# A change to a kernel

A Trainium2 kernel in raw Bass. Each change is traced through the code before it is run; then its result is given, and at the end why.

## The inputs

From the reference program:

~~~python
kernel_name = 'mk_xattn_ffn_d2_seqx_r8_3f48c3'
~~~

The reference program's inputs, by name, type and shape:

~~~text
x: float32 [16, 64, 512]
ctx_4096: float32 [16, 64, 512]
L0_ffn_U1: float32 [512, 128]
L0_ffn_V1: float32 [128, 2752]
L0_ffn_U2: float32 [1376, 128]
L0_ffn_V2: float32 [128, 512]
L0_ffn_b1: float32 [2752]
L0_ffn_b2: float32 [512]
L1_xattn_Wq: float32 [1536, 512]
L1_xattn_Wk: float32 [384, 512]
L1_xattn_Wv: float32 [384, 512]
L1_xattn_Wo: float32 [512, 1536]
L1_ffn_gate_w: float32 [16, 512]
L1_ffn_bias: float32 [16]
L1_ffn_Wg: float32 [16, 256, 512]
L1_ffn_Wu: float32 [16, 256, 512]
L1_ffn_Wd: float32 [16, 512, 256]
L1_ffn_Sg: float32 [256, 512]
L1_ffn_Su: float32 [256, 512]
L1_ffn_Sd: float32 [512, 256]
~~~

## The kernel

This version passes the check below. Parts that the changes do not touch are left out, as marked.

~~~python
from contextlib import ExitStack
import concourse.bass as bass
from concourse import mybir
F32 = mybir.dt.float32
I32 = mybir.dt.int32
U32 = mybir.dt.uint32
ALU = mybir.AluOpType
ACT = mybir.ActivationFunctionType
AX_X = mybir.AxisListType.X
P = 128
QD = 32
B, S, D = 16, 64, 512
T = B * S
J = T // P
KC = D // P
DH = 8
RANK, INTER = 128, 1376
NF = -(-INTER // P)
LASTF = INTER - (NF - 1) * P
G, HG, HD = 4, 4, 96
NQT = G * 3
E, I, TOPK = 16, 256, 4
EW = (KC + I // P) * D
ENTRIES = 48
TILES = T * TOPK // P + E - 1
RING = 4
PIECES = EW // D
EARLY = 4
WARM = 12
EPS = 1e-5
SCALE = float(HD) ** -0.5
def build(nc, x_d, ctx_d, ctxT_d, cst_d, u1_d, v1_d, u2_d, v2_d, b1_d, b2_d,
          wq_d, wk_d, wv_d, wo_d, gw_d, gb_d, we_d, ws_d, free_d, out_d):
    slot_d = nc.dram_tensor("slot_rows", ((P + 1) * P, D), F32, kind="Internal").ap()
    quads_d = slot_d.rearrange("(c a j) (b e) -> c b j a e", a=4, j=QD, b=4)
    zrow_d = nc.dram_tensor("second_norm_rows", (2, P, D), F32, kind="Internal").ap()
    zquad_d = zrow_d.rearrange("n (a j) (b e) -> n b j a e", a=4, b=4)
    id_d = nc.dram_tensor("slots", (P, 2 * P), F32, kind="Internal").ap()
    with ExitStack() as stack:
        def sb(name, shape, dt=F32):
            return stack.enter_context(nc.sbuf_tensor(name, shape, dt))
        def sem(name):
            return stack.enter_context(nc.semaphore(name))
# ... lines 44 to 101 left out
        zgT = rq[:, 3072:3584].rearrange("p (n i) -> p n i", n=2)
        yrow = rq[:, 3584:4608].rearrange("p (n d) -> p n d", n=2)
        ylast = rq[:, 4608:5632].rearrange("p (n d) -> p n d", n=2)
        kvm = sb("kvm", [P, 2, P])
        zquad = sb("zquad", [P, D])
# ... lines 107 to 143 left out
        tf = sb("tf", [P, 8])
        tab = sb("tab", [6, ENTRIES], I32)
        head = sb("head", [P, 8], I32)
        ringi = sb("ringi", [P, E], I32)
        idrow = sb("idrow", [P, P, 2])
        ids = sb("ids", [P, P + 1], I32)
        wts = sb("wts", [P, P + 1])
        sidx = sb("sidx", [P, 4], I32)
        blank = rq[:, 7168:8192]
        ps = stack.enter_context(nc.psum_tensor("ps", [P, 8, 512], F32))
# ... lines 154 to 208 left out
        s_pn = sem("probs_done")
        s_o = sem("pv_done")
        s_oc = sem("pv_copied")
        s_op = sem("o_projection_done")
        s_x3 = sem("x3_done")
        s_fill = sem("slot_rows_zeroed")
        s_zs = [sem(f"rows_placed{k}") for k in range(TOPK)]
        s_mk = sem("expert_mask_done")
        s_top = sem("first_token_sorted")
        s_front = sem("front_experts_ready")
        s_free = sem("free_column_done")
        s_sl = sem("slots_done")
        s_sc = [sem(f"ids_scattered{k}") for k in range(TOPK)]
        s_tabl = sem("load_table_done")
        s_tabc = sem("table_columns_done")
        s_tabt = sem("table_columns_transposed")
        s_tab = sem("tables_done")
        s_idl = sem("slot_tokens_loaded")
        s_idt = sem("slot_tokens_transposed")
        s_ids = sem("slot_tokens_ready")
        s_hg = sem("shared_gate_up_done")
        s_hraw = sem("shared_gate_up_kept")
        s_hsil = sem("shared_silu_done")
        s_hz = sem("shared_act_done")
        s_hd = sem("shared_down_done")
        s_x4 = sem("x4_done")
        s_wdma = [sem(f"expert_weights_dma{i}") for i in range(2)]
        s_w = sem("expert_weights_ready")
        s_giw = sem("pool_waits_passed")
        s_gx = [sem(f"rows_loaded{i}") for i in range(2)]
        s_txc = sem("rows_transposed")
        s_eg = sem("expert_gate_up_done")
        s_esil = sem("expert_silu_done")
        s_ez = sem("expert_act_done")
        s_tz = sem("act_transposed")
        s_tzc = sem("act_copied")
        s_ed = sem("expert_down_done")
        s_yc = sem("expert_rows_copied")
        s_si = sem("scatter_index_ready")
        s_ys = [sem(f"expert_rows_added{i}") for i in range(2)]
        s_out = sem("output_started")
        ctx_units = []
        for h in range(2):
            ctx_units += [("v", j, 0) for j in range(4 * h, 4 * h + 4)]
            ctx_units += [("k", t, h, 0) for t in range(3)]
        lat_units = []
        for h in range(2):
            lat_units.append([("v", j, 1) for j in range(4 * h, 4 * h + 2)] + [("k", t, h, 1) for t in range(3)]
                             + [("v", j, 1) for j in range(4 * h + 2, 4 * h + 4)])
        prog = []
        fill = list(ctx_units)
        def unit():
            return ("kv", fill.pop(0))
        prog += [("a_stat", 0), ("a_prep", 0), ("a_stat", 1), ("kv_half",), ("a_t", 0), unit(), ("a_prep", 1), unit(),
                 ("a_q", 0), ("a_stat", 2), ("a_kvs", 0), ("a_t", 1), ("a_prep", 2), unit(), ("a_q", 1), ("a_stat", 3)]
        for j in range(J):
            if j + 1 < J:
                prog.append(("a_kvs", j + 1))
            prog += [("a_out", j), ("x1", j)]
            if j + 2 < J:
                prog += [("a_t", j + 2), ("a_q", j + 2)]
            prog.append(unit())
            if j >= 2:
                prog.append(("ln_z", 1, j - 2))
            if j >= 1:
                prog.append(("ln_stat", 1, j - 1))
            if j + 4 < J:
                prog.append(("a_stat", j + 4))
            if j + 3 < J:
                prog.append(("a_prep", j + 3))
            if j >= 3:
                prog.append(("ln_t", 1, j - 3))
            if j == 3:
                prog.append(unit())
        prog += [("f_in", 0), ("ln_t", 1, J - 3)]
        for h in range(2):
            beside = {0: [(1, 6), (1, 7)], 1: [(2, j) for j in range(4)]}[h]
            for c in range(NF):
                prog.append(("f_gu", h, c))
                if h == 1 and c < 2:
                    prog += [("f_out", j) for j in ((1, 2), (3,))[c]]
                if (h, c) == (0, 1):
                    prog.append(unit())
                if c:
                    prog.append(("f_z", h, c - 1))
                i = c // 2
                if c % 2 == 0 and i < len(beside):
                    if beside[i] != (1, 6):
                        prog.append(("ln_stat", *beside[i]))
                if c % 2 == 1 and i < len(beside):
                    prog.append(("ln_z", *beside[i]))
                if h == 0 and c % 2 == 0 and 1 <= i <= len(beside):
                    prog.append(("ln_t", *beside[i - 1]))
                if h == 1 and c in (6, 8, 10):
                    prog.append(("ln_t", 2, c // 2 - 3))
            prog.append(unit() if h == 0 else ("kv", lat_units[0][0]))
            prog += [("f_z", h, NF - 1), ("f_oz", h)]
            if h == 1:
                prog.append(("kv", lat_units[0][1]))
            if h == 0:
                prog.append(("f_in", 1))
            for j in (range(1), range(4, 8))[h]:
                prog.append(("f_out", j))
        prog += [("ln_t", 2, 3), ("q", 0, 0)]
        for i, u in enumerate(lat_units[0][2:]):
            if i < 4:
                prog.append(("ln_stat", 2, 4 + i))
            prog.append(("kv", u))
            if i < 4:
                prog.append(("ln_z", 2, 4 + i))
            if i >= 2:
                prog.append(("ln_t", 2, 2 + i))
            if i in (1, 3, 4):
                prog.append(("q", 0, (i + 1) // 2 + i // 4))
        prog.append(("ln_t", 2, 7))
        NU = 2 * B
        tail_of = ((10, 1, "ln_z"), (11, 2, "ln_t"), (12, 1, "gate"), (13, 1, "place"))
        WAY = [((7, 0, "op0"), (9, 0, "op1"), (9, 1, "ln_stat")) + tail_of,
               ((7, 0, "op0"), (8, 0, "op1"), (9, 1, "ln_stat")) + tail_of,
               ((6, 0, "op0"), (7, 0, "op1"), (7, 1, "ln_stat"), (8, 1, "ln_z"), (9, 2, "ln_t"), (9, 1, "gate"),
                (10, 1, "place"))]
        def way(n, place):
            here = [(what, 3, j) if what[:3] == "ln_" else (what, j)
                    for j in range(J) for off, at, what in WAY[(j >= 4) + (j >= 5)]
                    if at == place and n == 4 * j + off + ((j, what) == (0, "place"))]
            prog.extend(sorted(here, key=lambda step: ("ln_z", "ln_stat").index(step[0]) if step[0] in ("ln_z", "ln_stat") else 2))
        BESIDE = {25: (0,), 28: (1,), 32: (2,)}
        since = len(prog)
        for n in range(NU + 1):
            if n < NU:
                prog.append(("s", n))
            prog += [("gate_v", step[1]) for step in prog[since:] if step[0] == "gate"]
            since = len(prog)
            if n == 14:
                prog.append(("gate_b", 0))
            if n < len(lat_units[1]):
                prog.append(("kv", lat_units[1][n]))
            for j in BESIDE.get(n, ()):
                prog.append(("sh_gu", j))
            if n < NU:
                prog.append(("pn", n))
            q, r = n // 8, n % 8
            if q < 3 and r % 2 == 0:
                prog.append(("q", q + 1, r // 2))
            way(n, 0)
            if 1 <= n <= NU:
                prog.append(("t", n - 1))
            way(n, 2)
            if 2 <= n <= NU + 1:
                prog.append(("pv", n - 2))
            way(n, 1)
            if n == 13:
                prog.append(("front",))
        prog += [("sh_gu", 3), ("pv", NU - 1), ("ln_t", 3, J - 2), ("op0", J - 1), ("gate", J - 2), ("gate_v", J - 2)]
        prog += [("sh_silu", a) for a in range(EARLY // 2)]
        prog += [("op1", J - 1), ("ln_stat", 3, J - 1), ("place", J - 2), ("sh_gu", 4), ("ln_z", 3, J - 1), ("sh_d", 0),
                 ("ln_t", 3, J - 1), ("sh_d", 1), ("gate", J - 1), ("gate_v", J - 1), ("sh_gu", 5), ("place", J - 1),
                 ("count",), ("route", 0), ("sh_gu", 6), ("route", 1), ("sh_d", 2), ("sh_d", 3), ("sh_gu", 7), ("tables",),
                 ("sh_d", 4), ("sh_d", 5), ("sh_d", 6), ("sh_d", 7)]
        def order(kinds):
            return {step: i for i, step in enumerate(p for p in prog if p[0] in kinds and p[:2] != ("ln_t", 2))}
        TRN = order(("a_t", "ln_t", "t", "gate", "front", "place", "count"))
        KVN = order(("kv",))
        LNN = order(("ln_z",))
        STN = order(("a_stat", "ln_stat"))
        block = stack.enter_context(nc.Block())
        def halves(unit):
            return slice(S * unit[-1], S * unit[-1] + S)
        def load_expert(sp, expert, at, landed):
            for c in range(PIECES):
                sp.dma_start(ering[:, bass.ds(at + c * D, D)],
                             we_d[bass.ds(expert, 1), :, c * D:(c + 1) * D].rearrange("a p n -> (a p) n")).then_inc(landed, 16)
        def load_block(eng, block_of, par, landed, parts=range(4)):
            for b in parts:
                eng.dma_start(xrow[b * QD:(b + 1) * QD, par, :].rearrange("p (a e) -> p a e", a=4),
                              quads_d[bass.ds(block_of, 1), b, :, :, :].rearrange("x j a e -> (x j) a e")).then_inc(landed, 16)
        def load_first_block(eng):
            for b in range(4):
                eng.dma_start(xrow[b * QD:(b + 1) * QD, 0, :].rearrange("p (a e) -> p a e", a=4),
                              quads_d[0, b, :, :, :]).then_inc(s_gx[0], 16)
        RANK_IN = (6, 2)
        EARLY_KV = len(ctx_units) + len(lat_units[0])
        def kv_bank(n):
            return ps[:, {12: 7, 13: 7, 14: 7, 15: 2}.get(n, 6 + n % 2 if n < EARLY_KV else 7), :]
        def shared_bank(i):
            return ps[:, (4 if i < J - 2 else 2) + i % 2, :]
        def shared_down(j):
            return ps[:, (6 if j < J - 2 else 0) + j % 2, :]
        @block.sync
        def _(sp):
            def load_wo(i):
                sp.dma_start(wo[:, 6 * i:6 * i + 6, :], wo_d.rearrange("p (m d) -> p m d", m=NQT)[:, 6 * i:6 * i + 6, :])\
                    .then_inc(s_wo[i], 16)
# ... lines 402 to 435 left out
            def turn_rows(j):
                sp.wait_ge(s_z, LNN[("ln_z", 2, j)] + 1)
                sp.dma_start(zrow_d[j % 2], zrow[:, LNN[("ln_z", 2, j)] % 2, :]).then_inc(s_zst[j % 2], 16)
                if j:
                    sp.wait_ge(s_zt2, j)
                sp.wait_ge(s_zst[j % 2], 16 * (j // 2 + 1))
                for b in range(4):
                    sp.dma_start(zquad[b * QD:(b + 1) * QD, :].rearrange("p (a e) -> p a e", a=4),
                                 zquad_d[j % 2, b, :, :, :]).then_inc(s_zld, 16)
# ... lines 445 to 458 left out
            sp.wait_ge(s_front, 1)
            front_of = [sp.value_load(fronti[0:1, i:i + 1], min_val=0, max_val=E - 1) for i in range(2)]
            sp.wait_ge(s_s, NU)
            for i in range(2):
# ... lines 463 to 469 left out
            sp.wait_ge(s_tab, 1)
            load_block(sp, sp.value_load(tab[0:1, 1:2], min_val=0, max_val=P), 1, s_gx[1], range(2))
            for j in range(J):
                sp.wait_ge(s_x4, j + 1)
                sp.dma_start(out_d[j * P:(j + 1) * P, :], xr[:, j, :]).then_inc(s_out, 16)
            sp.wait_ge(s_tabl, 1)
            loads = sp.value_load(head[0:1, 2:3], min_val=TOPK, max_val=E)
            with sp.Fori(2, loads) as o:
                expert = sp.value_load(tab[4:5, bass.ds(o, 1)], min_val=0, max_val=E - 1)
                free = sp.value_load(tab[5:6, bass.ds(o, 1)], min_val=0, max_val=TILES)
                at = sp.value_load(ringi[0:1, bass.ds(o, 1)], min_val=0, max_val=(RING - 1) * EW)
                sp.wait_ge(s_ed, free + 1)
                load_expert(sp, expert, at, s_wdma[1])
                sp.wait_ge(s_wdma[1], 16 * PIECES * o)
                sp.sem_inc(s_w, 1)
        @block.gpsimd
        def _(pool):
            def link(ins, n=[0]):
                n[0] += 1
                ins.then_inc(chain_p, 1)
                pool.wait_ge(chain_p, n[0])
# ... lines 491 to 495 left out
            stats = [0]
            def root(col):
                stats[0] += 1
                pool.wait_ge(s_stat, stats[0])
                link(pool.tensor_scalar(ve[:, col:col + 1], mv[:, col, 1:2], EPS, None, ALU.add))
                pool.tensor_tensor(rstd[:, col:col + 1], ve[:, col:col + 1], half[:, :], ALU.pow).then_inc(s_rstd, 1)
            def place_ids(j):
                for k in range(TOPK):
                    if j:
                        pool.wait_ge(s_sc[k], 16 * j)
                    pool.indirect_dma_start(
                        out=id_d.rearrange("a (b c) -> (a b) c", c=2),
                        out_offset=bass.IndirectOffsetOnAxis(ap=sloti[:, j, k:k + 1], axis=0),
                        in_=tokw[:, j, k, :], in_offset=None).then_inc(s_sc[k], 16)
            for step in prog:
                if step[0] == "a_stat":
# ... lines 512 to 514 left out
                    pool.wait_ge(s_ac, j + 1)
                    pool.tensor_tensor(xr[:, j, :], xr[:, j, :], sout, ALU.add).then_inc(s_x1, 1)
                elif step[0] == "ln_stat":
                    root(J * step[1] + step[2])
                    if step[1] == 3 and step[2] >= J - 2:
                        place_ids(step[2] - 2)
                elif step[0] == "ln_z" and step[1] == 1:
                    j = step[2]
                    if j == 0:
                        pool.wait_ge(s_ffw, 6 * 16)
                    pool.wait_ge(s_z, LNN[step] + 1)
                    pool.tensor_tensor(xr[:, j, :], xr[:, j, :], b2, ALU.add).then_inc(s_xb, 1)
                elif step[0] == "place":
                    j = step[1]
                    pool.wait_ge(s_sl, j + 1)
                    if j == 0:
                        pool.wait_ge(s_idz, 16)
                        pool.wait_ge(s_fill, 5 * 16)
                    pool.wait_ge(s_z, LNN[("ln_z", 3, j)] + 1)
                    for k in range(TOPK):
                        if j:
                            pool.wait_ge(s_zs[k], 16 * j)
                        pool.indirect_dma_start(
                            out=slot_d, out_offset=bass.IndirectOffsetOnAxis(ap=sloti[:, j, k:k + 1], axis=0),
                            in_=zrow[:, LNN[("ln_z", 3, j)] % 2, :], in_offset=None).then_inc(s_zs[k], 16)
                    if j < J - 4:
                        place_ids(j)
            place_ids(J - 2)
            place_ids(J - 1)
            for k in range(TOPK):
                pool.wait_ge(s_sc[k], 16 * J)
            pool.dma_start(idrow[:, :, :].rearrange("p a c -> p (a c)"), id_d).then_inc(s_idl, 16)
            pool.wait_ge(s_tabl, 1)
            pool.wait_ge(s_tab, 1)
            pool.wait_ge(s_ids, 1)
            pool.wait_ge(s_free, 1)
            pool.wait_ge(s_pad, 16)
            pool.wait_ge(s_out, 16 * J)
            def add_rows(i, par, before, last=False):
                col = pool.value_load(tab[0:1, bass.ds(i, 1)], min_val=0, max_val=P)
                index = sidx[:, 2 + par:3 + par] if last else sidx[:, par:par + 1]
                if last:
                    pool.tensor_copy(index, ids[:, bass.ds(col, 1)]).then_inc(s_si, 1)
                if not isinstance(i, int) or i >= 2:
                    pool.wait_ge(s_ys[par], i * 8 if par == 0 else i * 8 - 8)
                if not last:
                    pool.tensor_copy(index, ids[:, bass.ds(col, 1)]).then_inc(s_si, 1)
                if before is not None:
                    pool.wait_ge(s_ys[1 - par], before)
                pool.wait_ge(s_si, i + 1)
                pool.wait_ge(s_yc, i + 1)
                pool.sem_inc(s_giw, 1)
                pool.indirect_dma_start(out=out_d, in_=ylast[:, par, :] if last else yrow[:, par, :], in_offset=None,
                                        out_offset=bass.IndirectOffsetOnAxis(ap=index, axis=0),
                                        compute_op=ALU.add).then_inc(s_ys[par], 16)
            def rows_before(i):
                return pool.value_load(tab[3:4, bass.ds(i, 1)], min_val=16, max_val=8 * TILES + 16)
            tail = pool.value_load(head[0:1, 4:5], min_val=28, max_val=TILES - 3)
            for i in range(4):
                add_rows(i, i % 2, (None, 16, 16, 32)[i])
            with pool.Fori(4, tail, 2) as n:
                for i, par in ((n, 0), (n + 1, 1)):
                    add_rows(i, par, rows_before(i))
            for i in range(4):
                add_rows(tail + i, i % 2, rows_before(tail + i), i >= 2)
            pool.wait_ge(s_ys[0], 8 * tail + 32)
            pool.wait_ge(s_ys[1], 8 * tail + 32)
        @block.scalar
        def _(act):
            act.dma_start(ctxT[:, 0:2, 0:256], ctxT_d[:, 0:2, 0:256]).then_inc(s_ct0[0], 16)
            act.dma_start(wv[:, 0:2, :], wv_d.rearrange("p (k m) -> p k m", k=KC)[:, 0:2, :]).then_inc(s_wv[0], 16)
            act.dma_start(ctxT[:, 2:4, 0:256], ctxT_d[:, 2:4, 0:256]).then_inc(s_ct0[1], 16)
            act.dma_start(ctxT[:, :, 256:512], ctxT_d[:, :, 256:512]).then_inc(s_ct[1], 16)
            act.dma_start(wk, wk_d.rearrange("p (k m) -> p k m", k=KC)).then_inc(s_wk, 16)
            act.wait_ge(s_ms, 2)
            act.activation(ssum[:, 0, :], zero[:, 0:4], ACT.Exp)
            def copied(step, dst):
                n = TRN[step]
                act.wait_ge(s_tr, n + 1)
                act.copy(dst, ps[:, n % 2, :] if len(dst.shape) == 2 else
                         ps[:, n % 2, :].rearrange("p (k t) -> p k t", k=KC)).then_inc(s_trc, 1)
            for step in prog:
                kind = step[0]
                if kind == "a_prep":
                    j = step[1]
                    act.wait_ge(s_c[j], 16)
                    act.wait_ge(s_ncm, j + 1)
                    if j >= 2:
                        act.wait_ge(s_tr, TRN[("a_t", j - 2)] + 1)
                    act.activation(ek[:, j % 2, :].rearrange("p (c b i) -> p b c i", c=KC, b=4),
                                   crow[:, j, :].rearrange("p (b c i) -> p b c i", b=4, c=KC), ACT.Exp, bias=ncm[:, j:j + 1],
                                   accum_out=ksum[:, j:j + 1]).then_inc(s_ek, 1)
                elif kind == "a_q":
                    j = step[1]
                    act.wait_ge(s_x[j], 16)
                    act.wait_ge(s_nmr, j + 1)
                    if j >= 2:
                        act.wait_ge(s_a, j - 1)
                    act.activation(eq[:, j % 2, :], xr[:, j, :], ACT.Exp, bias=nmr[:, j:j + 1],
                                   scale=rstd[:, j:j + 1]).then_inc(s_eq, 1)
                elif kind == "a_t":
                    j = step[1]
                    if j >= 2:
                        act.wait_ge(s_kvs, j - 1)
                    copied(step, ekT[:, j % 2, :])
                elif kind == "ln_t" and step[1] != 2:
                    copied(step, zT[:, :, step[2] * P:(step[2] + 1) * P])
                elif kind == "kv":
# ... lines 623 to 655 left out
                elif kind == "q":
                    _, q, g = step
                    if q == 1 and g == 0:
                        act.wait_ge(s_fill, 5 * 16)
                    act.wait_ge(s_q, 4 * q + g + 1)
# ... lines 661 to 663 left out
                elif kind == "s":
# ... lines 665 to 668 left out
                    for u in range(4):
                        e = act.activation(prob[:, n % 2, u, :], ps[:, 2 + n % 2, u * P:(u + 1) * P], ACT.Exp,
                                           bias=snm[:, n % 4, u:u + 1], scale=SCALE,
                                           accum_out=ssum[:, n % 4, u:u + 1])
                    e.then_inc(s_p, 1)
# ... lines 674 to 678 left out
                elif kind == "gate":
# ... lines 680 to 682 left out
                    if j:
                        act.wait_ge(s_mk, j)
                    act.activation(gsc[:, 0, :], ps[:, n % 2, 0:E], ACT.Exp, scale=-1.0).then_inc(s_trc, 1)
                elif kind in ("front", "place", "count"):
                    n = TRN[step]
                    act.wait_ge(s_tr, n + 1)
# ... lines 689 to 711 left out
                elif kind == "tables":
                    act.wait_ge(s_tabt, 1)
                    act.copy(tab[:, :], ps[0:6, 1, 0:ENTRIES]).then_inc(s_tab, 1)
            def z_copy(i, par):
                act.wait_ge(s_tz, i + 1)
                act.copy(zgT[:, par, :], ps[:, 2 + par, 0:I]).then_inc(s_tzc, 1)
            def silu(i, par):
                act.wait_ge(s_eg, i + 1)
                act.activation(sg[:, par, :], ps[:, 4 + par, 0:I], ACT.Silu).then_inc(s_esil, 1)
            def x_load(i, par):
                block_of = act.value_load(tab[0:1, bass.ds(i, 1)], min_val=0, max_val=P)
                act.wait_ge(s_txc, i - 1)
                load_block(act, block_of, par, s_gx[par])
            act.wait_ge(s_tab, 1)
            for k in range(TOPK):
                act.wait_ge(s_zs[k], 16 * J)
            load_block(act, act.value_load(tab[0:1, 1:2], min_val=0, max_val=P), 1, s_gx[1], range(2, 4))
            act.wait_ge(s_tabl, 1)
            tail = act.value_load(head[0:1, 4:5], min_val=28, max_val=TILES - 3)
            def act_step(i, par, more=True):
                z_copy(i - 1, 1 - par)
                if more:
                    x_load(i + 3, 1 - par)
                silu(i, par)
            x_load(2, 0)
            silu(0, 0)
            x_load(3, 1)
            silu(1, 1)
            z_copy(0, 0)
            x_load(4, 0)
            silu(2, 0)
            z_copy(1, 1)
            x_load(5, 1)
            act.wait_ge(s_idt, 1)
            act.copy(wts[:, 0:P], ps[:, 0, P:2 * P])
            act.copy(ids[:, 0:P], ps[:, 0, 0:P]).then_inc(s_ids, 1)
            act_step(3, 1)
            with act.Fori(4, tail, 2) as n:
                act_step(n, 0)
                act_step(n + 1, 1)
            act_step(tail, 0)
            act_step(tail + 1, 1, more=False)
            act_step(tail + 2, 0, more=False)
            z_copy(tail + 2, 0)
            silu(tail + 3, 1)
            z_copy(tail + 3, 1)
        @block.vector
        def _(dve):
            count = [0]
            def link(ins):
                count[0] += 1
                ins.then_inc(chain_v, 1)
                dve.wait_ge(chain_v, count[0])
            def probs(n):
                dve.wait_ge(s_p, n + 1)
                link(dve.reciprocal(srs[:, n % 4, :], ssum[:, n % 4, :]))
                dve.tensor_tensor(prob[:, n % 2, :, :], prob[:, n % 2, :, :],
                                  srs[:, n % 4, :].rearrange("p (u a) -> p u a", a=1).to_broadcast((P, 4, P)),
                                  ALU.mult).then_inc(s_pn, 1)
            def pick(row, j, to):
                link(dve.tensor_tensor(ohs[:, :, :], onehot[:, j, :, :],
                                       row.rearrange("p (a e) -> p a e", a=1).to_broadcast((P, TOPK, E)), ALU.mult))
                link(dve.tensor_reduce(to, ohs[:, :, :], AX_X, ALU.add))
            nt, used, endT, startT, ordi, ordx, skip, one, tmp = (tb[:, i, :] for i in range(1, 10))
            hit = tt[:, 0:E]
            ue = tt[:, E:2 * E]
            eu = tt[:, 2 * E:3 * E]
            def chosen(to, row, op, key, values):
                link(dve.scalar_tensor_tensor(hit, row, key, values, op, ALU.mult))
                return dve.tensor_reduce(to, hit, AX_X, ALU.add)
            def route_loads():
                dve.wait_ge(s_trc, TRN[("count",)] + 1)
                g8 = tt[:, 0:E * 8].rearrange("p (e m) -> p e m", m=8)
                link(dve.tensor_tensor(g8, nE.rearrange("p (e a) -> p e a", a=1).to_broadcast((P, E, 8)),
                                       m128.rearrange("p (a m) -> p a m", a=1).to_broadcast((P, E, 8)), ALU.is_gt))
                link(dve.tensor_reduce(nt, g8, AX_X, ALU.add))
                link(dve.tensor_scalar(used, nt, 0.0, None, ALU.is_gt))
                link(dve.tensor_tensor_scan(ordi, one, used, 0.0, ALU.mult, ALU.add))
                link(dve.tensor_tensor(ordx, ordi, used, ALU.subtract))
                link(dve.tensor_tensor(ue, used, erow[:, :], ALU.mult))
                link(dve.tensor_copy(tf[:, 2:3], ordi[:, E - 1:E]))
                link(dve.tensor_tensor_scan(endT, one, nt, 0.0, ALU.mult, ALU.add))
                half_tiles = tt[:, 3 * E:3 * E + 24]
                link(dve.tensor_scalar(half_tiles, odd24, endT[:, E - 1:E], None, ALU.is_le))
                link(dve.tensor_reduce(tf[:, 5:6], half_tiles, AX_X, ALU.add))
                link(dve.tensor_scalar(tf[:, 3:4], tf[:, 5:6], 2.0, -5.0, ALU.mult, ALU.add))
                link(dve.tensor_scalar(tf[:, 4:5], tf[:, 5:6], 2.0, -4.0, ALU.mult, ALU.add))
                dve.tensor_copy(head[:, 2:5], tf[:, 2:5]).then_inc(s_tabl, 1)
            def route_columns():
# ... lines 801 to 804 left out
                link(dve.tensor_tensor(eu, endT, used, ALU.mult))
                link(dve.tensor_scalar(behind, part, endT[:, E - 1:E], None, ALU.is_ge))
                link(chosen(cols[:, 0:1], startT, ALU.is_le, part, skip))
                link(dve.tensor_scalar(cols[:, 0:1], cols[:, 0:1], part, float(P), ALU.add, ALU.min))
                link(dve.scalar_tensor_tensor(cols[:, 0:1], behind, float(P), cols[:, 0:1], ALU.mult, ALU.max))
                link(chosen(cols[:, 1:2], startT, ALU.is_le, part, used))
                link(dve.tensor_scalar(order, cols[:, 1:2], -1.0, None, ALU.add))
                link(chosen(cols[:, 2:3], iota16, ALU.is_equal, order, ringo))
                link(chosen(cols[:, 3:4], startT, ALU.is_equal, part, used))
# ... lines 814 to 817 left out
            def turn(i, par):
                dve.wait_ge(s_gx[par], i * 32 + (64 if par == 0 else 32))
                if not isinstance(i, int) or i >= 2:
                    dve.wait_ge(s_eg, i - 1)
                dve.transpose(xT[:, par, :].rearrange("p (k a j) -> p a k j", k=KC, a=4),
                              xrow[:, par, :].rearrange("p (a k i) -> p a k i", a=4, k=KC)).then_inc(s_txc, 1)
            def assign(j):
                link(dve.tensor_tensor(onehot[:, j, :, :],
                                       idxf[:, 0:TOPK].rearrange("p (k a) -> p k a", a=1).to_broadcast((P, TOPK, E)),
                                       erow[:, :].rearrange("p (a e) -> p a e", a=1).to_broadcast((P, TOPK, E)),
                                       ALU.is_equal))
                link(dve.tensor_reduce(mask[:, j, :], onehot[:, j, :, :].rearrange("p k e -> p e k"), AX_X, ALU.add))
                dve.tensor_tensor(mcum[:, j + 1, :], mcum[:, j, :], mask[:, j, :], ALU.add).then_inc(s_mk, 1)
                link(dve.tensor_reduce(wsum[:, :], top8[:, 0:TOPK], AX_X, ALU.add))
                link(dve.tensor_scalar(wsum[:, :], wsum[:, :], 1e-20, None, ALU.add))
                link(dve.reciprocal(wsum[:, :], wsum[:, :]))
                link(dve.tensor_scalar(tokw[:, j, :, 1], top8[:, 0:TOPK], wsum[:, 0:1], None, ALU.mult))
            def stat(col, src):
                link(dve.bn_stats(st[:, col % 2, :], src))
                dve.bn_aggr(mv[:, col, :], st[:, col % 2, :]).then_inc(s_stat, 1)
            for step in prog:
                kind = step[0]
                if kind == "a_stat":
                    j = step[1]
                    dve.wait_ge(s_c[j], 16)
                    link(dve.tensor_reduce(cmx[:, j:j + 1], crow[:, j, :], AX_X, ALU.max))
                    dve.tensor_scalar(ncm[:, j:j + 1], cmx[:, j:j + 1], -1.0, None, ALU.mult).then_inc(s_ncm, 1)
                    dve.wait_ge(s_x[j], 16)
                    stat(j, xr[:, j, :])
# ... lines 847 to 877 left out
                elif kind == "ln_z":
                    _, layer, j = step
                    n = LNN[step]
                    col = J * layer + j
                    dve.wait_ge(s_stat, STN[("ln_stat", layer, j)] + 1)
                    dve.wait_ge(s_rstd, STN[("ln_stat", layer, j)] + 1)
                    if n >= 2:
# ... lines 885 to 889 left out
                        if old[1] == 3:
                            for k in range(TOPK):
                                dve.wait_ge(s_zs[k], 16 * (old[2] + 1))
                    dve.tensor_scalar(zrow[:, n % 2, :], xr[:, j, :], mv[:, col, 0:1], rstd[:, col:col + 1],
                                      ALU.subtract, ALU.mult).then_inc(s_z, 1)
                elif kind == "ln_t" and step[1] == 2:
                    j = step[2]
                    dve.wait_ge(s_zld, 64 * (j + 1))
# ... lines 898 to 914 left out
                elif kind == "q":
                    _, q, g = step
                    if q == 1 and g == 0:
                        dve.wait_ge(s_fill, 5 * 16)
                    dve.wait_ge(s_q, 4 * q + g + 1)
# ... lines 920 to 924 left out
                elif kind == "s":
# ... lines 926 to 929 left out
                    link(dve.tensor_reduce(smx[:, n % 4, :], ps[:, 2 + n % 2, :].rearrange("p (u s) -> p u s", u=4),
                                           AX_X, ALU.max))
                    dve.tensor_scalar(snm[:, n % 4, :], smx[:, n % 4, :], -SCALE, None, ALU.mult).then_inc(s_snm, 1)
                elif kind == "pn":
                    probs(step[1])
                elif kind == "pv":
# ... lines 936 to 939 left out
                    dve.wait_ge(s_o, n + 1)
                    if j >= 2 and b % 2 == 0 and hf == 0:
                        dve.wait_ge(s_op, j - 1)
                    src = ps[:, 6, :].rearrange("p (g h q) -> p g h q", g=2, h=HG)
# ... lines 944 to 953 left out
                elif kind == "gate_v":
                    j = step[1]
                    if j == 0:
# ... lines 957 to 959 left out
                        link(dve.tensor_copy(tokw[:, :, :, 0],
                                             tokid[:, 0:J].rearrange("p (j a) -> p j a", a=1).to_broadcast((P, J, TOPK))))
                        link(dve.tensor_copy(ids[:, P:P + 1], tokid[:, J:J + 1]))
                        link(dve.tensor_copy(ringi[:, :], ringo))
                        link(dve.memset(one, 1.0))
                        link(dve.memset(skip[:, 0:1], 0.0))
                        dve.memset(wts[:, P:P + 1], 0.0).then_inc(s_free, 1)
                    dve.wait_ge(s_trc, TRN[("gate", j)] + 1)
                    link(dve.tensor_scalar(gsc[:, 1, :], gsc[:, 0, :], 1.0, None, ALU.add))
                    link(dve.reciprocal(gsc[:, 2, :], gsc[:, 1, :]))
                    link(dve.tensor_tensor(gsc[:, 3, :], gsc[:, 2, :], gb[:, :], ALU.add))
# ... lines 971 to 978 left out
                elif kind == "gate_b":
# ... lines 980 to 984 left out
                    link(dve.tensor_tensor(hi, front[:, 0:1], front[:, 1:2], ALU.max))
                    link(dve.tensor_scalar(gsc[:, 1, :], iota16, -2.0, None, ALU.add))
                    link(dve.scalar_tensor_tensor(gsc[:, 2, :], gsc[:, 1, :], lo, gsc[:, 1, :], ALU.is_ge, ALU.add))
                    link(dve.scalar_tensor_tensor(erow[:, :], gsc[:, 2, :], hi, gsc[:, 2, :], ALU.is_ge, ALU.add))
# ... lines 989 to 991 left out
                    assign(0)
                elif kind == "place":
                    j = step[1]
                    dve.wait_ge(s_trc, TRN[step] + 1)
                    dve.wait_ge(s_mk, j + 1)
                    link(dve.tensor_tensor(slot[:, :], pos[:, :], iota16c, ALU.add))
                    pick(slot[:, :], j, slotf[:, :])
                    dve.tensor_copy(sloti[:, j, :], slotf[:, :]).then_inc(s_sl, 1)
                elif kind == "route":
                    (route_loads, route_columns)[step[1]]()
                elif kind == "sh_silu":
                    a = step[1]
                    dve.wait_ge(s_hsil, a + 1)
                    dve.wait_ge(s_hraw, 2 * a + 2)
                    dve.tensor_tensor(zs[:, a, :], graw[:, 2 * a + 1, :], shg[a], ALU.mult).then_inc(s_hz, 1)
                elif kind == "sh_gu" and step[1] >= EARLY and step[1] % 2:
                    i = step[1]
                    a = i // 2
                    dve.wait_ge(s_hsil, a + 1)
                    dve.wait_ge(s_hg, i + 1)
                    dve.tensor_tensor(zs[:, a, :], shared_bank(i), shg[a % 2], ALU.mult).then_inc(s_hz, 1)
                elif kind == "sh_d":
                    j = step[1]
                    if j == J - 4:
                        turn(0, 0)
                    if j == J - 1:
                        turn(1, 1)
                    dve.wait_ge(s_hd, j + 1)
                    dve.wait_ge(s_x3, j + 1)
                    dve.tensor_tensor(xr[:, j, :], shared_down(j), xr[:, j, :], ALU.add).then_inc(s_x4, 1)
            def mul(i, par):
                dve.wait_ge(s_esil, i + 1)
                dve.tensor_tensor(zg[:, par, :], ps[:, 4 + par, I:2 * I], sg[:, par, :], ALU.mult).then_inc(s_ez, 1)
            def column(i):
                return dve.value_load(tab[0:1, bass.ds(i, 1)], min_val=0, max_val=P)
            def y_copy(i, par, last=False):
                col = column(i)
                dve.wait_ge(s_ed, i + 2)
                if not last and (not isinstance(i, int) or i >= 2):
                    dve.wait_ge(s_ys[par], i * 8 if par == 0 else i * 8 - 8)
                dve.tensor_scalar(ylast[:, par, :] if last else yrow[:, par, :], ps[:, 6 + par, :], wts[:, bass.ds(col, 1)], None,
                                  ALU.mult).then_inc(s_yc, 1)
            dve.wait_ge(s_tabl, 1)
            tail = dve.value_load(head[0:1, 4:5], min_val=28, max_val=TILES - 3)
            for i in range(3):
                mul(i, i % 2)
                if i < 2:
                    turn(i + 2, i % 2)
            dve.wait_ge(s_ids, 1)
            y_copy(0, 0)
            turn(4, 0)
            mul(3, 1)
            y_copy(1, 1)
            with dve.Fori(4, tail + 2, 2) as n:
                for i, par in ((n, 0), (n + 1, 1)):
                    turn(i + 1, 1 - par)
                    mul(i, par)
                    y_copy(i - 2, par)
            turn(tail + 3, 1)
            mul(tail + 2, 0)
            y_copy(tail, 0)
            y_copy(tail + 1, 1)
            mul(tail + 3, 1)
            for i in range(2):
                y_copy(tail + 2 + i, i, True)
        @block.tensor
        def _(pe):
            pe.wait_ge(s_ms, 2)
            for i in range(WARM):
                pe.matmul(ps[:, 3, 0:P], zero[:, :], zero[:, :], start=True, stop=True)
            def context_loaded(j):
                if j < 2:
                    for i in range(2):
                        pe.wait_ge(s_ct0[i], 16)
                else:
                    pe.wait_ge(s_ct[j // 2], 16)
            def tbank(step):
                n = TRN[step]
                if n >= 2:
                    pe.wait_ge(s_trc, n - 1)
                return ps[:, n % 2, :]
            def transposes(bank, src, n):
                for c in range(n):
                    mm = pe.transpose(bank[:, c * P:(c + 1) * P], src[:, c * P:(c + 1) * P], ident)
                return mm
            def normed(layer, j):
                if layer == 2:
                    pe.wait_ge(s_zt2, j + 1)
                else:
                    pe.wait_ge(s_trc, TRN[("ln_t", layer, j)] + 1)
            def dense(out, lhs, rhs, n):
                for k in range(n):
                    mm = pe.matmul(out, lhs(k), rhs(k), start=(k == 0), stop=(k == n - 1))
                return mm
            def shared_act(j, c):
                at = (2 * c + j % 2) * P
                return zs[:, j // 2, at:at + P]
            def half_unit(j, i):
                for k in (2 * i, 2 * i + 1):
                    mm = pe.matmul(kv_bank(j)[:, 0:G * HD], ctxT[:, k, j * P:(j + 1) * P], wv[:, k, :],
                                   start=(k == 0), stop=(k == KC - 1))
                return mm
            for step in prog:
# ... lines 1095 to 1122 left out
                elif kind == "kv":
# ... lines 1124 to 1155 left out
                    else:
                        j = unit[1]
                        dense(kv_bank(n)[:, 0:G * HD], lambda k: src[:, k, j * P:(j + 1) * P],
                              lambda k: weights[1][:, k, :], KC).then_inc(s_pr, 1)
                elif kind == "ln_t" and step[1] != 2:
                    n = LNN[("ln_z", *step[1:])]
                    pe.wait_ge(s_z, n + 1)
# ... lines 1163 to 1272 left out
                elif kind == "gate":
# ... lines 1274 to 1276 left out
                    dense(tbank(step)[:, 0:E], lambda k: zT[:, k, j * P:(j + 1) * P], lambda k: gw[:, k, :], KC)\
                        .then_inc(s_tr, 1)
                elif kind == "place":
                    j = step[1]
                    pe.wait_ge(s_mk, j + 1)
# ... lines 1282 to 1312 left out
                elif kind == "tables":
                    pe.wait_ge(s_tabc, 1)
                    pe.wait_ge(s_trc, len(TRN))
                    pe.matmul(ps[0:6, 1, 0:ENTRIES], cols[:, :], ident[:, 0:ENTRIES], start=True, stop=True).then_inc(s_tabt, 1)
                elif kind == "sh_d" and step[1] < J - 1:
                    j = step[1]
                    pe.wait_ge(s_hz, j // 2 + 1)
# ... lines 1320 to 1328 left out
            def last_down():
                j = J - 1
                dense(shared_down(j), lambda c: shared_act(j, c),
                      lambda c: wsh[:, (KC + c) * D:(KC + c + 1) * D], I // P).then_inc(s_hd, 1)
            def up(sem, value):
                if not isinstance(value, int) or value > 0:
                    pe.wait_ge(sem, value)
            def slot_of(i):
                return pe.value_load(tab[2:3, bass.ds(i, 1)], min_val=0, max_val=(RING - 1) * EW)
            def load_of(i):
                return pe.value_load(tab[1:2, bass.ds(i, 1)], min_val=1, max_val=E)
            def gate_up(i, par, load, at):
                pe.wait_ge(s_w, load)
                pe.wait_ge(s_txc, i + 1)
                up(s_ez, i - 1)
                dense(ps[:, 4 + par, :], lambda k: xT[:, par, k * P:(k + 1) * P],
                      lambda k: ering[:, bass.ds(at + k * D, D)], KC).then_inc(s_eg, 1)
            def act_in(i, par, copied):
                pe.wait_ge(s_ez, i + 1)
                up(s_tzc, copied)
                transposes(ps[:, 2 + par, :], zg[:, par, :], I // P).then_inc(s_tz, 1)
            def down(i, par, copied, at):
                pe.wait_ge(s_tzc, i + 1)
                up(s_yc, copied)
                dense(ps[:, 6 + par, :], lambda c: zgT[:, par, c * P:(c + 1) * P],
                      lambda c: ering[:, bass.ds(at + (KC + c) * D, D)], I // P).then_inc(s_ed, 1)
            pe.wait_ge(s_tabl, 1)
            pe.wait_ge(s_tab, 1)
            first = load_of(0), slot_of(0)
            last_down()
            def pe_step(i, par, copied=None):
                old = slot_of(i - 2)
                load, at = load_of(i), slot_of(i)
                down(i - 2, par, i - 3 if copied is None else copied, old)
                act_in(i - 1, 1 - par, i - 2)
                gate_up(i, par, load, at)
            pe.sem_inc(s_ed, 1)
            gate_up(0, 0, *first)
            load, at = load_of(1), slot_of(1)
# ... lines 1368 to 1379 left out
            pe_step(3, 1)
            tail = pe.value_load(head[0:1, 4:5], min_val=28, max_val=TILES - 3)
            with pe.Fori(4, tail + 2, 2) as n:
                pe_step(n, 0)
                pe_step(n + 1, 1)
            copied = pe.value_load(head[0:1, 3:4], min_val=27, max_val=TILES - 4)
            pe_step(tail + 2, 0, copied)
            old, load, at = slot_of(tail + 1), load_of(tail + 3), slot_of(tail + 3)
# ... lines 1388 to 1394 left out
_INS = ["x", "ctx", "ctxT", "consts", "U1", "V1", "U2", "V2", "b1", "b2", "Wq", "Wk", "Wv", "Wo",
        "gate", "bias", "experts", "shared", "free_slots"]
def kernel(**inputs):
# ... lines 1398 to 1403 left out
    def chunks(w):
        n = w.shape[0] // P
        return np.ascontiguousarray(w.reshape(n, P, -1).transpose(1, 0, 2).reshape(P, -1))
    def quads(w):
        return np.ascontiguousarray(w.reshape(4, KC, QD, -1).transpose(0, 2, 1, 3).reshape(P, -1))
# ... lines 1409 to 1423 left out
    cst[:, 0:P] = np.eye(P)
    cst[:, P:2 * P] = (i[:, None] // DH == i[None, :] // DH)
    cst[:, 2 * P:3 * P] = (i[:, None] < i[None, :])
    cst[:, 3 * P:4 * P] = 1
    c0 = 4 * P
# ... lines 1429 to 1432 left out
    cst[:, c0 + 120:c0 + 144] = 2 * np.arange(1, 25) - 1
    cst[:, c0 + 144:c0 + 153] = P * np.arange(J + 1)[None, :] + i[:, None]
    cst[:, c0 + 153] = np.where(i % 2 == 0, 8 * i - 16, 8 * i - 8)
    cst[:, c0 + 154] = i - RING
    free = np.zeros((P, P, 2), f)
    free[:, :, 0] = T + i[None, :]
    def expert(g, u, d, quads=False):
        gu = np.concatenate([g.T, u.T], axis=1)
        if quads:
            gu = gu.reshape(4, KC, QD, 2 * I).transpose(1, 0, 2, 3)
        gu = gu.reshape(KC, P, 2 * I)
        return np.concatenate([gu.transpose(1, 0, 2).reshape(P, -1), chunks(d.T)], axis=1)
# ... lines 1445 to 1459 left out
    for name in _INS:
        arr = np.ascontiguousarray(host[name])
        arrays[f"in_{name}"] = arr
        args.append(nc.dram_tensor(f"in_{name}", arr.shape, _mybir.dt.from_np(arr.dtype), kind="ExternalInput").ap())
    out = nc.dram_tensor("out", (T + P, D), F32, kind="ExternalOutput").ap()
# ... lines 1465 to 1468 left out
~~~

## The check

Each version is built for the chip and then run in the instruction-level simulator with its race detector on. The run must end, and the outputs must be finite and agree with the reference within bounds. A version can fail by a data race, a semaphore race, a deadlock, NaN or inf, wrong values, a read of memory that it has not written, or a refusal by the build. The simulator fills memory that was never written with NaN and refuses most reads of bytes that still belong to an earlier tile.

## Change 1, to the kernel above

~~~diff
--- before.py
+++ after.py
@@ -244,6 +244,7 @@
         s_tzc = sem("act_copied")
         s_ed = sem("expert_down_done")
         s_yc = sem("expert_rows_copied")
+        s_ych = sem("last_rows_half_copied")
         s_si = sem("scatter_index_ready")
         s_ys = [sem(f"expert_rows_added{i}") for i in range(2)]
         s_out = sem("output_started")
@@ -550,11 +551,13 @@
             pool.wait_ge(s_free, 1)
             pool.wait_ge(s_pad, 16)
             pool.wait_ge(s_out, 16 * J)
+            def last_index(i, par):
+                col = pool.value_load(tab[0:1, bass.ds(i, 1)], min_val=0, max_val=P)
+                pool.tensor_copy(sidx[:, 2 + par:3 + par], ids[:, bass.ds(col, 1)]).then_inc(s_si, 1)
             def add_rows(i, par, before, last=False):
-                col = pool.value_load(tab[0:1, bass.ds(i, 1)], min_val=0, max_val=P)
                 index = sidx[:, 2 + par:3 + par] if last else sidx[:, par:par + 1]
-                if last:
-                    pool.tensor_copy(index, ids[:, bass.ds(col, 1)]).then_inc(s_si, 1)
+                if not last:
+                    col = pool.value_load(tab[0:1, bass.ds(i, 1)], min_val=0, max_val=P)
                 if not isinstance(i, int) or i >= 2:
                     pool.wait_ge(s_ys[par], i * 8 if par == 0 else i * 8 - 8)
                 if not last:
@@ -563,6 +566,8 @@
                     pool.wait_ge(s_ys[1 - par], before)
                 pool.wait_ge(s_si, i + 1)
                 pool.wait_ge(s_yc, i + 1)
+                if last and par:
+                    pool.wait_ge(s_ych, 1)
                 pool.sem_inc(s_giw, 1)
                 pool.indirect_dma_start(out=out_d, in_=ylast[:, par, :] if last else yrow[:, par, :], in_offset=None,
                                         out_offset=bass.IndirectOffsetOnAxis(ap=index, axis=0),
@@ -576,7 +581,11 @@
                 for i, par in ((n, 0), (n + 1, 1)):
                     add_rows(i, par, rows_before(i))
             for i in range(4):
-                add_rows(tail + i, i % 2, rows_before(tail + i), i >= 2)
+                before = rows_before(tail + i)
+                if i == 2:
+                    last_index(tail + 2, 0)
+                    last_index(tail + 3, 1)
+                add_rows(tail + i, i % 2, before, i >= 2)
             pool.wait_ge(s_ys[0], 8 * tail + 32)
             pool.wait_ge(s_ys[1], 8 * tail + 32)
         @block.scalar
@@ -755,6 +764,10 @@
             z_copy(tail + 2, 0)
             silu(tail + 3, 1)
             z_copy(tail + 3, 1)
+            col = act.value_load(tab[0:1, bass.ds(tail + 3, 1)], min_val=0, max_val=P)
+            act.wait_ge(s_ed, tail + 5)
+            act.activation(ylast[:, 1, D // 2:], ps[:, 7, D // 2:], ACT.Copy,
+                           scale=wts[:, bass.ds(col, 1)]).then_inc(s_ych, 1)
         @block.vector
         def _(dve):
             count = [0]
@@ -1029,7 +1042,8 @@
                 dve.wait_ge(s_ed, i + 2)
                 if not last and (not isinstance(i, int) or i >= 2):
                     dve.wait_ge(s_ys[par], i * 8 if par == 0 else i * 8 - 8)
-                dve.tensor_scalar(ylast[:, par, :] if last else yrow[:, par, :], ps[:, 6 + par, :], wts[:, bass.ds(col, 1)], None,
+                n = D // 2 if last and par else D
+                dve.tensor_scalar(ylast[:, par, 0:n] if last else yrow[:, par, :], ps[:, 6 + par, 0:n], wts[:, bass.ds(col, 1)], None,
                                   ALU.mult).then_inc(s_yc, 1)
             dve.wait_ge(s_tabl, 1)
             tail = dve.value_load(head[0:1, 4:5], min_val=28, max_val=TILES - 3)
~~~

### Trace

1. The hunks, in order.
 - A new semaphore `s_ych` is allocated.
 - Pool gains `last_index(i, par)`, which loads `tab[0:1, i]`, copies one `ids` column into `sidx[:, 2 + par]` and increments `s_si`. `add_rows` keeps its own index copy only when `not last`.
 - `add_rows` with `last and par` also waits `s_ych >= 1`.
 - The closing Pool loop calls `last_index` for `tail + 2` and `tail + 3` before block `tail + 2` is added.
 - ScalarE, after its last `z_copy`, loads a column number, waits `s_ed >= tail + 5`, reads `ps[:, 7, 256:512]`, scales by a `wts` column and writes `ylast[:, 1, 256:512]`, incrementing `s_ych`.
 - VectorE's last `y_copy` with par 1 now covers columns 0:256 of `ps[:, 7]` and of `ylast[:, 1]`.

2. Does the Pool index count still agree with `pool.wait_ge(s_si, i + 1)`? Blocks 0 to `tail + 1` each make one copy, so `s_si` reaches `tail + 2`. The two hoisted copies take it to `tail + 3` and `tail + 4`. Block `tail + 2` needs `tail + 3`, which the copy into `sidx[:, 2]` supplies, since it comes first on the Pool stream. Block `tail + 3` needs `tail + 4`. With tail 28 the values are 31 and 32. Nothing else increments `s_si`, so the count closes.

3. Can the hoisted copies overwrite an index in use? Columns 2 and 3 of `sidx` are the `last` columns. Earlier blocks use columns 0 and 1, and each last column is written once. `ids` is covered by `pool.wait_ge(s_ids, 1)` for columns 0 to 127 and by `pool.wait_ge(s_free, 1)` for column 128. The value of `before` is loaded before the hoisted copies and passed as its own value, so block `tail + 2` waits for the same count as before.

4. Are the new `s_ed` counts reachable? PE starts with `pe.sem_inc(s_ed, 1)`, and every `down(i, ...)` adds one. After `down(tail + 3)` the value is 1 + `tail` + 4 = `tail + 5`. VectorE's final call waits `i + 2` with i = `tail + 3`, again `tail + 5`. ScalarE waits that same number, so the bank holds the finished product for both. The closing `down` is in omitted lines, but VectorE's unchanged wait requires the same count. ScalarE's new wait follows `z_copy(tail + 3, 1)`, which supplies what the last `down` needs, so no cycle forms.

5. Are the new operands written? `tab` is ScalarE's own copy, followed by its wait on `s_tab`. The first 128 columns of `wts` are ScalarE's copy, issued just ahead of `act.copy(ids[:, 0:P], ...).then_inc(s_ids, 1)`. VectorE waits `s_ids` before `y_copy(0, 0)`, the later downs wait `s_yc`, and ScalarE then waits `s_ed`; that chain returns to ScalarE after the copy. Column 128 is the VectorE memset with `s_free`, ahead of VectorE's `s_tabl` increment, which ScalarE waits for. Writer and reader are therefore ordered.

6. Are all of the output bytes made before the DMA? The last block on par 1 sends 512 columns. VectorE writes 0:256 and increments `s_yc`; ScalarE writes 256:512 and increments `s_ych`. Pool waits `s_yc >= tail + 4` and `s_ych >= 1` before `pool.indirect_dma_start`. Both halves have landed, disjoint in SBUF. The region of `rq` had earlier users in attention, whose PE reads precede the expert phase, and the `s_ed` wait follows them.

7. Is the ScalarE operand form legal? Input is fp32 PSUM, output fp32 SBUF, and the scale is a `[128,1]` fp32 column. A per-partition scale is already used by `scale=rstd[:, j:j + 1]`, and the Trainium skill's ScalarE page allows pointer scales. Copy's default bias is an immediate or a constant; nothing printed forbids it. The scale's register-held offset has a VectorE counterpart in `wts[:, bass.ds(col, 1)]`; the Trainium skill does not say more for ScalarE.

8. What orders the two reads of PSUM bank 7? VectorE: `dve.wait_ge(s_ed, i + 2)`, then `ps[:, 6 + par, 0:n]` with par 1, bank 7, partitions 0 to 127. ScalarE: `act.wait_ge(s_ed, tail + 5)`, then `ps[:, 7, D // 2:]`, bank 7, partitions 0 to 127. Both waits are released by one increment, from `down(tail + 3)`. ScalarE increments `s_ych`, which only Pool waits on; VectorE increments `s_yc`, which ScalarE never waits on here. No semaphore lies between the two reads in either direction.

9. Do the disjoint columns save it? Columns 0:256 and 256:512 at 4 bytes are bytes 0 to 1023 and 1024 to 2047 of one 2 KiB bank. The Trainium skill's PSUM page says any two different engines in one bank and quadrant at once raise a collision, reads against reads and disjoint columns included, and that colliding readers mostly return wrong data. All four quadrants are shared. Could one engine be delayed enough by design? VectorE has `y_copy(tail + 2, 0, True)` just before, waiting `s_ed >= tail + 4`; if that is still running, VectorE arrives late, yet nothing forces ScalarE to be finished by then. ScalarE's 256 columns take some hundreds of nanoseconds, so overlap is expected.

10. How do the neighbouring printed reads of shared banks behave? `silu` reads `ps[:, 4 + par, 0:I]`, and `mul` reads the other half of that bank only after `dve.wait_ge(s_esil, i + 1)`. So that pair is serialised; the new pair is not.

11. Weighing: index hoisting, counts, SBUF halves and operand writers close. The remaining fault is the unordered pair of VectorE and ScalarE reads of bank 7, released together. A detector that looks only for conflicts with a write would let it through, since both are reads, which keeps a real chance of passing. The likelier forecast is a PSUM bank conflict at the last block.

Verdict before the run: it fails with a data race (chance of passing: 36 in 100).

### Result

The version failed with a data race.

~~~text
PsumBankConflict: PSUM bank conflict (core 0): DVE READ(ps) and the earlier Activation READ(ps) both use PSUM bank 7, partitions 0-31, and nothing orders them: the earlier instruction is Activation instruction #544 and engine DVE is only synchronized with Activation instructions through #543.
Prior Instruction I-2291 : ACT Activation out=[dt.float32@rq_set+5376:[[8192, 128], [1, 256]]] in=[dt.float32@ps_set+3840:[[4096, 128], [1, 256]], 0, dt.float32@wts_set:R[Activation_tmp_2289][[129, 128], [1, 1]], 0] func=ActivationFunctionType.Copy  update:S[last_rows_half_copied]++1
Current Instruction I-3993 : DVE TensorScalarPtr out=[dt.float32@rq_set+5120:[[8192, 128], [1, 256]]] in=[dt.float32@ps_set+3584:[[4096, 128], [1, 256]], dt.float32@wts_set:R[DVE_tmp_3996][[129, 128], [1, 1]]] op0=AluOpType.mult reverse0=False op1=AluOpType.bypass reverse1=False apply_transpose=False is_tensor_scalar_addr=False is_scalar_tensor_tensor=False is_tensor_tensor_scan=False negate_second_output=False  update:S[expert_rows_copied]++1
~~~

## Trying a fix

Step 8 found it: Activation #544 reads bank 7 at `ps` offset 3840, DVE at 3584, both after `s_ed`; DVE is synchronized only through #543. A repair needs a wait between them. VectorE waiting `s_ych` keeps the split and lets ScalarE read beside `y_copy(tail + 2, 0, True)`, in bank 6.

~~~diff
--- before.py
+++ after.py
@@ -1043,4 +1043,6 @@
                 if not last and (not isinstance(i, int) or i >= 2):
                     dve.wait_ge(s_ys[par], i * 8 if par == 0 else i * 8 - 8)
+                if last and par:
+                    dve.wait_ge(s_ych, 1)
                 n = D // 2 if last and par else D
                 dve.tensor_scalar(ylast[:, par, 0:n] if last else yrow[:, par, :], ps[:, 6 + par, 0:n], wts[:, bass.ds(col, 1)], None,
~~~

The increment of `s_ych` sits on the ScalarE read itself, so VectorE's read of bank 7 now follows its completion. ScalarE's last inputs need only `mul(tail + 3, 1)` and earlier VectorE work, so no cycle is expected; the omitted last `down` is the small doubt. Pool still waits for both halves. A later fault could have been hidden in the final scatter, but its index counts close at `tail + 4`, which leaves passing by far the likelier result. Chance of passing: 93 in 100.

The patched version passed the check.

The run confirms that the wait on `s_ych` orders the two reads of bank 7, and that the counts close; no chip ran the patched version. The patch cures the fault and keeps the split, but gives up the overlap of the two half copies. The last `down`, which ScalarE's read awaits through `s_ed`, lies in left-out lines; that the run ended shows that no cycle passes through it. "A repair needs a wait between them" is too strict: by the PSUM page, halves split by partitions, 0 to 63 and 64 to 127, lie in different quadrants and may be read at once. That form was not run. Pool's own wait on `s_ych` is now redundant.

## Why change 1 failed

The deciding rule is the one that the check enforces: two engines' accesses to one bank and quadrant conflict when nothing orders them, reads against reads included, and disjoint columns do not help; the Trainium skill's PSUM page says that two engines there at once collide, with the same two points. In the passing kernel one VectorE instruction read the whole bank, and that single reader was the protection.

A chip would be harmed where the reads overlap: the page measured error 1004 and mostly wrong data for this pairing. Overlap in the failing version is likely, not run.

The trace in hindsight. Steps 8 and 9 decided it, and both hold: the first found the missing semaphore, the second applied the bank and quadrant rule to the column split.

The result settles the doubt in step 11 about a detector that "looks only for conflicts with a write": it reported one read against another. The patched version also settles step 7 for the check: the ScalarE Copy with a register-offset `wts` scale was built, ran and gave values within the bounds.

Step 4 leaned on left-out lines for the closing `down`, and said so. Step 6's remark on earlier users of the `rq` region also rests on lines not printed; the verdict needed neither.

To carry over. When two different engines access one PSUM bank and quadrant, as in an evacuation split by columns between ScalarE and VectorE, check that semaphores order the two accesses, directly or through a chain; disjoint columns and read-only access are not enough.
